# A change to a kernel

A Trainium2 kernel in raw Bass. Each change is traced through the code before it is run; then its result is given, and at the end why.

## The inputs

The reference program's inputs, by name, type and shape:

~~~text
x: float32 [2, 1024, 256]
ctx_1024: float32 [2, 64, 256]
mask_BxS2_bf1: bool [2, 64]
mask_SxS2_bk1: bool [1024, 64]
mask_BxSxS2_ik1: int32 [2, 1024, 64]
g_xattn: float32 [4]
g_ffn: float32 [4]
L0_xattn_Wq: float32 [256, 256]
L0_xattn_bq: float32 [256]
L0_xattn_Wk: float32 [256, 256]
L0_xattn_bk: float32 [256]
L0_xattn_Wv: float32 [256, 256]
L0_xattn_bv: float32 [256]
L0_xattn_Wo: float32 [256, 256]
L0_xattn_bo: float32 [256]
L0_xattn_gamma: float32 [256]
L0_xattn_beta: float32 [256]
L0_ffn_Wr: float32 [256, 8]
L0_ffn_br: float32 [8]
L0_ffn_W1: float32 [8, 256, 1024]
L0_ffn_b1: float32 [8, 1024]
L0_ffn_W2: float32 [8, 1024, 256]
L0_ffn_b2: float32 [8, 256]
L1_xattn_Wq: float32 [256, 256]
L1_xattn_bq: float32 [256]
L1_xattn_Wk: float32 [256, 256]
L1_xattn_bk: float32 [256]
L1_xattn_Wv: float32 [256, 256]
L1_xattn_bv: float32 [256]
L1_xattn_Wo: float32 [256, 256]
L1_xattn_bo: float32 [256]
L1_ffn_Wg: float32 [8, 256, 1024]
L1_ffn_Wu: float32 [8, 256, 1024]
L1_ffn_Wd: float32 [8, 1024, 256]
L2_xattn_Wq: float32 [256, 256]
L2_xattn_Wk: float32 [256, 256]
L2_xattn_Wv: float32 [256, 256]
L2_xattn_wq_h: float32 [256, 16]
L2_xattn_bq_h: float32 [16]
L2_xattn_wk_h: float32 [256, 16]
L2_xattn_bk_h: float32 [16]
L2_xattn_wv_h: float32 [256, 16]
L2_xattn_bv_h: float32 [16]
L2_xattn_Wo: float32 [256, 256]
L2_ffn_router_w: float32 [8, 256]
L2_ffn_w1: float32 [8, 256, 1024]
L2_ffn_b1: float32 [8, 1024]
L2_ffn_w2: float32 [8, 1024, 256]
L2_ffn_b2: float32 [8, 256]
L3_xattn_wq_kernel: float32 [256, 256]
L3_xattn_wq_bias: float32 [256]
L3_xattn_wk_kernel: float32 [256, 256]
L3_xattn_wk_bias: float32 [256]
L3_xattn_wv_kernel: float32 [256, 256]
L3_xattn_wv_bias: float32 [256]
L3_xattn_wo_kernel: float32 [256, 256]
L3_xattn_wo_bias: float32 [256]
L3_ffn_gate_w: float32 [256, 8]
L3_ffn_gate_b: float32 [8]
L3_ffn_w1: float32 [8, 256, 1024]
L3_ffn_b1: float32 [8, 1024]
L3_ffn_w2: float32 [8, 1024, 256]
L3_ffn_b2: float32 [8, 256]
~~~

## The kernel

This version passes the check below. Parts that the changes do not touch are left out, as marked.

~~~python
from contextlib import ExitStack
import numpy as np
import concourse.bass as bass
from concourse import mybir
ALU = mybir.AluOpType
ACT = mybir.ActivationFunctionType
AX = mybir.AxisListType
F32 = mybir.dt.float32
F32R = mybir.dt.float32r
BF16 = mybir.dt.bfloat16
U8 = mybir.dt.uint8
I32 = mybir.dt.int32
U32 = mybir.dt.uint32
P = 128
B, SEQ, D = 2, 1024, 256
S2 = 64
T = B * SEQ
NT = T // P
TB = NT // B
KD = D // P
GROUP = 4
GT = GROUP * P
NG = NT // GROUP
# ... lines 24 to 27 left out
E = 8
F = 1024
FC = F // P
# ... lines 31 to 39 stand in the diff
IR = {0: 256, 2: 384, 3: 384}
TOPK = {0: 1, 2: 1, 3: 2}
# ... lines 42 to 45 left out
PIECE = 1024
def build(nc, a, out, subs):
    with ExitStack() as ctx:
        def sb(name, shape, dt=F32, stack=ctx):
            return stack.enter_context(nc.sbuf_tensor(name, shape, dt))
        def sem(name):
            return ctx.enter_context(nc.semaphore(name))
        xs = sb("xs", [P, NT, D])
        lnx = sb("lnx", [P, NT, D])
        xT = sb("xT", [P, KD, T])
        ident = sb("ident", [P, P])
# ... lines 57 to 61 left out
        zero = sb("zero", [P, 1])
        primer = sb("primer", [P, 8])
        gates = sb("gates", [P, 8])
        gates_raw = sb("gates_raw", [P, 8])
        ctx_sb = sb("ctx_sb", [P, D])
        ctxT = sb("ctxT", [P, KD, P])
        bn = sb("bn", [P, NT, 6])
        st_sum, st_dif, st_m2, st_sq, st_var, st_std, st_rstd, st_mean = (
# ... lines 70 to 77 stand in the diff
        b1c = sb("b1c", [P, 4, E * FC])
        b2c = sb("b2c", [P, 4, E * KD])
        tri = sb("tri", [P, P], BF16)
        ones_b = sb("ones_b", [P, P], BF16)
        mask_b = sb("mask_b", [P, NT, E], BF16)
# ... lines 83 to 102 left out
        y_tok = {l: nc.dram_tensor(f"y_tok{l}", (TOPK[l] * T, D), F32, kind="Internal").ap() for l in TOPK}
# ... lines 104 to 143 left out
        with ExitStack() as a0_mem:
# ... lines 145 to 157 left out
            q_inv = asb("q_inv", [P, 2, KD, GT])
            q_o = asb("q_o", [P, KD, GT])
        xTh = sb("xTh", [P, KD, T], F32R)
        xTl = sb("xTl", [P, KD, T], F32R)
        h_act = sb("h_act", [P, 2, GT])
# ... lines 163 to 168 stand in the diff
        const_done, gates_done = sem("const_done"), sem("gates_done")
        ctx_tr, ctxT_done = sem("ctx_tr"), sem("ctxT_done")
        bn_done, var_done, std_done, ln_done = sem("bn_done"), sem("var_done"), sem("std_done"), sem("ln_done")
        tr_done, xt_done, xl_done = sem("tr_done"), sem("xt_done"), sem("xl_done")
        x_done, link_s, out_done = sem("x_done"), sem("link_s"), sem("out_done")
        a0_kv, a0_kmin, a0_kexp, a0_k, a0_kvcopy = (
            sem(f"a0_{n}") for n in ("kv", "kmin", "kexp", "k", "kvcopy"))
        a0_q, a0_r, a0_add, a0_den, a0_t, a0_num, a0_o, a0_proj, a0_res, a0_beta, a0_xb, a0_gam, std_ln = (
# ... lines 177 to 185 stand in the diff
            sem(f"m_{n}") for n in ("ptr", "pta", "ptd", "av", "rs", "oh", "otr", "ot", "proj", "bo"))
        m_tab = sem("m_tab")
        in_moe, zeroed = sem("in_moe"), sem("zeroed")
        r_logits, r_sub, r_exp, r_mask, r_rank, r_idx = (sem(f"r_{n}") for n in ("logits", "sub", "exp", "mask", "rank", "idx"))
        r_item, r_code, r_hot, r_tok, ln_kept = sem("r_item"), sem("r_code"), sem("r_hot"), sem("r_tok"), sem("ln_kept")
        x_tr, x_hi, x_lo, y_out, y_tr, y_copied = (
            sem(n) for n in ("x_tr", "x_hi", "x_lo", "y_out", "y_tr", "y_copied"))
        m_act, y_half = sem("m_act"), sem("y_half")
        x_in = [sem("x_in0"), sem("x_in1")]
# ... lines 195 to 200 stand in the diff
            return v
        block = ctx.enter_context(nc.Block())
        x_dram = a["x"].rearrange("b (t p) d -> p (b t) d", p=P)
# ... lines 204 to 210 stand in the diff
            if name in COUNTS:
                PIECES[name], _, CHUNKS[name], EXPERTS[name] = at
                at = [x + y for x, y in zip(at, COUNTS[name])]
        LOADS, at = {}, [0, 0, 0, 0]
# ... lines 215 to 221 stand in the diff
            before = [b for b in MOE if b < l]
            MC[f"ffn{l}"] = sum(ITEMS[b] * FC for b in before)
            FETCHED[l] = sum(TOPK[b] for b in before + [l])
            HOT[l] = NG * sum(TOPK[b] for b in before)
            ROW_MOVES[l] = [sum((ITEMS[b] + 1 - s) // 2 * (IR[b] // P) for b in before) for s in range(2)]
        PRIMED = 4
        WAT = {layer: i + 1 for i, layer in enumerate(l for l in (0, 1, 2, 3) if f"attn{l}" in subs)}
        MASKS = {layer: i + 1 for i, layer in enumerate(l for l in (1, 2, 3) if f"attn{l}" in subs)}
        N = {name: i for i, name in enumerate(subs)}
        @block.sync
        def _(sp):
# ... lines 233 to 239 left out
            def load_moe():
# ... lines 241 to 244 left out
                sp.dma_start(rb[:, 0, :], row(a["L0_ffn_br"], E)).then_inc(in_moe, 16)
                sp.dma_start(rb[:, 3, :], row(a["L3_ffn_gate_b"], E)).then_inc(in_moe, 16)
            def zero_outputs():
# ... lines 248 to 255 stand in the diff
                    sp.wait_ge(w_lo, PIECES[f"ffn{layer}"] + 4 * u + q + 1)
                    if q < 2:
                        sp.dma_start(wraw[:, q, :], w1.rearrange("e (k p) f -> e k p f", p=P)[e, q]).then_inc(w_in[q], 16)
                    else:
                        sp.dma_start(wraw[:, q, :].rearrange("p (c d) -> p c d", c=4),
# ... lines 261 to 266 left out
            def moe(layer):
# ... lines 268 to 278 left out
                for g in range(NG):
                    for c in range(TOPK[layer]):
                        dst = lnx if c == 0 else y_second
                        sp.dma_start(dst[:, g * GROUP:(g + 1) * GROUP, :], rows[c][:, g * GROUP:(g + 1) * GROUP, :]).then_inc(fetched[g], 16)
            def load_wat(n):
                if n > 0:
                    before = max(l for l in range(n) if f"attn{l}" in N)
# ... lines 286 to 295 left out
            def load_vectors(layer, n):
                sp.wait_ge(x_done, NT * n)
                for i, v in enumerate(("bv", "bo")):
                    sp.dma_start(brow[:, i, :], row(a[f"L{layer}_{v}"], D)).then_inc(in_bias, 16)
                for i, v in enumerate(("bq", "bk")):
                    sp.dma_start(bcol[:, KD * i:KD * (i + 1)], a[f"L{layer}_{v}"]).then_inc(in_bias, 16)
                if layer == 1:
                    sp.dma_start(mask8[:, 0:B, :], a["mask_BxS2_bf1"].rearrange("(o b) s -> o b s", o=1).to_broadcast([P, B, S2])).then_inc(in_mask, 16)
# ... lines 304 to 319 stand in the diff
                sp.dma_start(bh[:, :], a["attn2_bias"]).then_inc(in_a2, 16)
                sp.dma_start(bvh[:, :], row(a["L2_xattn_bv_h"], HD)).then_inc(in_a2, 16)
                sp.dma_start(mask8[:, :, :], a["mask_SxS2_bk1"].rearrange("(t p) s -> p t s", p=P)).then_inc(in_mask, 16)
            if "ffn0" in N:
# ... lines 324 to 326 left out
            if "ffn0" in N:
# ... lines 328 to 330 left out
                load_vectors(1, N["attn1"])
# ... lines 332 to 337 stand in the diff
            for layer in (2, 3):
                if layer == 3 and "attn3" in N:
                    load_vectors(3, N["attn3"])
                if f"ffn{layer}" in N:
                    sp.wait_ge(w_lo, PRIMED + PIECES[f"ffn{layer}"])
# ... lines 343 to 355 left out
        def _(pool):
# ... lines 357 to 384 left out
            pool.memset(primer[:, 5:6], 0.0).then_inc(y_out, PRIMED)
# ... lines 386 to 394 stand in the diff
            pool.tensor_scalar(brow0[:, 3:5, :], brow0[:, 3:5, :], gates[:, 0:1], None, ALU.mult).then_inc(a0_beta, 1)
# ... lines 396 to 400 left out
            def mha(layer, m, n):
# ... lines 402 to 413 left out
                for i in range(NT):
                    pool.tensor_tensor(xs[:, i, :], xs[:, i, :], brow[:, 2, :], ALU.add).then_inc(m_bo, 1)
                with pool.Fori(0, NT, 2) as i:
                    for j in range(2):
# ... lines 418 to 437 stand in the diff
                def lower(u, q):
                    pool.wait_ge(w_hi, PIECES[name] + 4 * u + q + 1)
                    pool.tensor_tensor(wlo[:, u % 2, q, :], wraw[:, q, :], whi[:, u % 2, q, :].bitcast(F32), ALU.subtract).then_inc(w_lo, 1)
# ... lines 441 to 463 left out
                for e in range(items):
# ... lines 465 to 474 left out
                    if low:
                        lower(e + 1, 3)
                scatter(items - 1)
            if "ffn0" in N:
                moe(0)
# ... lines 480 to 486 stand in the diff
                    pool.tensor_copy(ctxD[:, :, :, r, :], ctxT[:, :, :].rearrange("p k (b s) -> p k b s", b=B)).then_inc(a2_pool, 1)
# ... lines 488 to 495 left out
        def _(pe):
            def mm(out_, lhsT, rhs, start, stop):
                return pe.matmul(out_, lhsT, rhs, start=start, stop=stop)
# ... lines 499 to 517 left out
            def attn0():
# ... lines 519 to 527 left out
                def query(s):
# ... lines 529 to 531 left out
                    blk = slice(s * GT, (s + 1) * GT)
# ... lines 533 to 584 left out
            def mha(layer, m, n):
# ... lines 586 to 656 left out
                step(NT - 1, 1, ahead=False)
# ... lines 658 to 728 stand in the diff
                pe.wait_ge(in_moe, 16 * 11)
                def router(g):
                    pe.wait_ge(xt_done, NG * n + g + 1)
# ... lines 732 to 747 left out
                used = IR[layer] // P * items
# ... lines 749 to 762 left out
                def up(e, s, f, start=False):
                    c = CHUNKS[name] + e * FC + f
                    if f == 0:
                        pe.wait_ge(w_lo, PRIMED + PIECES[name] + 4 * e + 2)
                        pe.wait_ge(x_lo, EXPERTS[name] + e + 1)
                    if not start or f >= 2:
                        pe.wait_ge(f_lo, c - 1)
                    w = slice(f * P, (f + 1) * P)
                    tok = slice(s * GT * 2, s * GT * 2 + cap)
                    o = ps[:, f % 2, 0:cap]
                    for k in range(KD):
                        mm(o, whi[:, s, k, w], xTh[:, k, tok], k == 0, False)
                        mm(o, whi[:, s, k, w], xTl[:, k, tok], False, False)
                        last = mm(o, wlo[:, s, k, w], xTh[:, k, tok], False, k == KD - 1)
                    last.then_inc(f_up, 1)
                def down(e, s, f):
                    c = CHUNKS[name] + e * FC + f
                    if f % 4 == 0:
                        pe.wait_ge(w_lo, PRIMED + PIECES[name] + 4 * e + 3 + f // 4)
                    pe.wait_ge(f_lo, c + 1)
                    if f == 0:
                        pe.wait_ge(y_out, PRIMED + EXPERTS[name] + e - 1)
                    for d in range(KD):
                        w = slice((f % 4) * D + d * P, (f % 4) * D + (d + 1) * P)
                        q = 2 + f // 4
                        o = ps[:, 2 + 2 * s + d, 0:cap]
                        mm(o, whi[:, s, q, w], h_hi[:, f % 4, 0:cap], f == 0, False)
                        mm(o, whi[:, s, q, w], h_lo[:, f % 4, 0:cap], False, False)
                        last = mm(o, wlo[:, s, q, w], h_hi[:, f % 4, 0:cap], False, f == FC - 1)
                    last.then_inc(f_used, 1)
# ... lines 793 to 889 left out
        def _(act):
# ... lines 891 to 897 left out
            def copy_turned(n, dst, wide=False):
                for g in range(NG):
                    act.wait_ge(tr_done, NG * n + g + 1)
                    act.activation(dst[:, :, g * GT:(g + 1) * GT], ps[:, (g if wide else g % 2) * 2:(g if wide else g % 2) * 2 + 2, :],
                                   ACT.Copy).then_inc(xt_done, 1)
# ... lines 903 to 910 left out
                def copy(g):
                    act.wait_ge(tr_done, g + 1)
                    act.activation(xT[:, :, g * GT:(g + 1) * GT], ps[:, 2 + g % 2 * 2:4 + g % 2 * 2, :], ACT.Copy).then_inc(xt_done, 1)
# ... lines 914 to 954 left out
            def mha(layer, m, n):
# ... lines 956 to 991 left out
                step(NT - 2, 0, queries=False)
# ... lines 993 to 1018 stand in the diff
                func = {0: ACT.Relu, 2: ACT.Gelu, 3: ACT.Relu}[layer]
                def weights_upper(u, s, q):
                    act.wait_ge(w_in[q], 16 * (LOADS[name][q] + u + 1))
                    act.activation(whi[:, s, q, :], wraw[:, q, :], ACT.Copy).then_inc(w_hi, 1)
# ... lines 1023 to 1089 left out
        def _(dve):
# ... lines 1091 to 1190 left out
            def mha(layer, m, n):
# ... lines 1192 to 1208 left out
                if layer == 1:
                    nb = B
                    src = mask8[:, 0:B, :]
                else:
                    nb = NT
                    src = mask32[:, :, :]
# ... lines 1215 to 1261 left out
                step(NT - 1, 1, ahead=False)
# ... lines 1263 to 1311 stand in the diff
                next_stats(n, NT - 1)
            def per_token(v, k=E):
                return v.unsqueeze(2).to_broadcast([P, NT, k])
# ... lines 1315 to 1415 left out
                def lower(e, f):
                    dve.wait_ge(f_hi, CHUNKS[name] + e * FC + f + 1)
                    dve.tensor_tensor(h_lo[:, f % 4, 0:cap], ps[:, f % 2, 0:cap], h_hi[:, f % 4, 0:cap].bitcast(F32), ALU.subtract).then_inc(f_lo, 1)
# ... lines 1419 to 1539 left out
    for layer, names in ((1, "L1_xattn_b{}"), (3, "L3_xattn_w{}_bias")):
# ... lines 1541 to 1544 left out
    for layer in (0, 1):
# ... lines 1546 to 1549 left out
    for layer, (router, w, b) in {0: ("L0_ffn_Wr", "W", "b"), 2: ("L2_ffn_router_w", "w", "b"), 3: ("L3_ffn_gate_w", "w", "b")}.items():
# ... lines 1551 to 1563 left out
~~~

## The check

Each version is built for the chip and then run in the instruction-level simulator with its race detector on. The run must end, and the outputs must be finite and agree with the reference within bounds. A version can fail by a data race, a semaphore race, a deadlock, NaN or inf, wrong values, a read of memory that it has not written, or a refusal by the build. The simulator fills memory that was never written with NaN and refuses most reads of bytes that still belong to an earlier tile.

## Change 1, to the kernel above

~~~diff
--- before.py
+++ after.py
@@ -31,9 +31,18 @@
 LN_EPS = 1e-5
 BIG = 3.0e38
 MASKED = {1: -10000.0, 2: -1.0e9, 3: -1.0e9}
-HALF = F // 2
-FH = HALF // P
-UNITS = 2 * E
+FH = 4
+QUARTER = F // 4
+UNITS = 4 * E
+PAIRED = 2 * GT
+UP = {n: i + 1 for i, n in enumerate(("g2", "g5", "u2", "u5", "g1", "u1", "g3", "g6", "u3", "u6", "g7", "u7", "g4", "u4"))}
+COPY = {n: i + 1 for i, n in enumerate(("g2", "g5", "u2", "u5", "g3", "u3"))}
+SUM = {n: i + 1 for i, n in enumerate(("g11", "u11", "g12", "u12", "g22", "u22"))}
+CHUNK = {n: i + 1 for i, n in enumerate(("11", "12", "22", "21"))}
+X_OPS = {n: i for i, n in enumerate(("21", "T1", "11", "22", "T2", "T3", "T4"))}
+W_OPS = {n: i for i, n in enumerate(("11", "12", "22", "S1", "S3", "S2", "S4"))}
+PRODUCTS = {1: ("11", "11"), 2: ("12", "21"), 3: ("S4", "22"), 4: ("22", "T4"), 5: ("S1", "T1"), 6: ("S2", "T2"), 7: ("S3", "T3")}
+UP_COLS, W_COLS = 7 * 2 * P, 7 * 2 * P + 2 * D
 SLOTS = 3 * P
 CAP = {0: 256, 2: 384, 3: 320}
 ITEMS = {0: T // 256 + E - 1, 2: E, 3: E}
@@ -70,8 +79,9 @@
             sb(n, [P, NT]) for n in ("st_sum", "st_dif", "st_m2", "st_sq", "st_var", "st_std", "st_rstd", "st_mean"))
         wat = sb("wat", [P, 4, KD, D])
         wraw = sb("wraw", [P, 4, PIECE])
-        whi = sb("whi", [P, 2, 4, PIECE], F32R)
-        wlo = sb("wlo", [P, 2, 4, PIECE], F32R)
+        wsplit = sb("wsplit", [P, 16 * PIECE], F32R)
+        whi = wsplit[:, 0:8 * PIECE].rearrange("p (s q w) -> p s q w", s=2, q=4)
+        wlo = wsplit[:, 8 * PIECE:16 * PIECE].rearrange("p (s q w) -> p s q w", s=2, q=4)
         ps = ctx.enter_context(nc.psum_tensor("ps", [P, 8, 512], F32))
         wr = sb("wr", [P, 4, KD, E])
         rb = sb("rb", [P, 4, E])
@@ -163,6 +173,19 @@
         h_32 = sb("h_32", [P, 2, GT])
         h_hi = sb("h_hi", [P, FH, GT], F32R)
         h_lo = sb("h_lo", [P, FH, GT], F32R)
+        pair_w = wsplit[:, 0:4 * W_COLS].rearrange("p (s h w) -> p s h w", s=2, h=2)
+        pair_up = [[pair_w[:, z, h, 0:UP_COLS].rearrange("p (o m w) -> p o m w", o=7, m=2) for h in range(2)] for z in range(2)]
+        pair_down = [[pair_w[:, z, h, UP_COLS:W_COLS].rearrange("p (i d) -> p i d", i=2) for h in range(2)] for z in range(2)]
+        pair_x_rest = wsplit[:, 4 * W_COLS:4 * W_COLS + 6 * PAIRED].rearrange("p (h o t) -> p h o t", h=2, o=3)
+        lnx_flat = lnx[:, :, :].rearrange("p t d -> p (t d)")
+        kept23 = lnx_flat[:, 0:PAIRED].rearrange("p (m t) -> p m t", m=2)
+        x_sums = lnx_flat[:, PAIRED:3 * PAIRED].rearrange("p (o t) -> p o t", o=4)
+        kept5 = lnx_flat[:, 3 * PAIRED:4 * PAIRED].rearrange("p (m t) -> p m t", m=2)
+        zero_row = lnx_flat[:, PAIRED:PAIRED + D]
+        raw_flat = wraw[:, :, :].rearrange("p q w -> p (q w)")
+        raw_up = [raw_flat[:, z * 6 * D:z * 6 * D + 4 * D].rearrange("p (m k i w) -> p m k i w", m=2, k=KD, i=2) for z in range(2)]
+        raw_down = [raw_flat[:, z * 6 * D + 4 * D:(z + 1) * 6 * D].rearrange("p (i d) -> p i d", i=2) for z in range(2)]
+        w_sums = raw_flat[:, 12 * D:16 * D].rearrange("p (o m w) -> p o m w", o=4, m=2)
         in_ctx, in_gate = sem("in_ctx"), sem("in_gate")
         in_x = [sem(f"in_x{g}") for g in range(NG)]
         in_wat, in_bias, in_mask = sem("in_wat"), sem("in_bias"), sem("in_mask")
@@ -177,9 +200,13 @@
             sem(f"a0_{n}") for n in
             ("q", "r", "add", "den", "t", "num", "o", "proj", "res", "beta", "xb", "gam", "ln"))
         w_in = [sem(f"w_in{q}") for q in range(4)]
-        w_hi, w_lo, w_used = sem("w_hi"), sem("w_lo"), sem("w_used")
-        f_up, f_act, f_h, f_hi, f_lo, f_used, f_yevac, f_back = (
-            sem(f"f_{n}") for n in ("up", "act", "h", "hi", "lo", "used", "yevac", "back"))
+        w_hi, w_lo = sem("w_hi"), sem("w_lo")
+        f_up, f_hi, f_lo, f_used, f_back = (sem(f"f_{n}") for n in ("up", "hi", "lo", "used", "back"))
+        p_raw = [sem("p_raw0"), sem("p_raw1")]
+        p_wsum, p_whi, p_wup, p_wdown = (sem(f"p_{n}") for n in ("wsum", "whi", "wup", "wdown"))
+        p_xsum, p_xhi, p_xlo = (sem(f"p_{n}") for n in ("xsum", "xhi", "xlo"))
+        p_up, p_copy, p_sum, p_act, p_h, p_hi, p_lo, p_down, p_y = (
+            sem(f"p_{n}") for n in ("up", "copy", "sum", "act", "h", "hi", "lo", "down", "y"))
         m_kv, m_kt, m_kblk, m_q, m_qt, m_s, m_min, m_max, m_sub, m_exp = (
             sem(f"m_{n}") for n in ("kv", "kt", "kblk", "q", "qt", "s", "min", "max", "sub", "exp"))
         m_ptr, m_pta, m_ptd, m_av, m_rs, m_oh, m_otr, m_ot, m_proj, m_bo = (
@@ -195,6 +222,16 @@
         y_st = [sem("y_st0"), sem("y_st1")]
         fetched = [sem(f"fetched{g}") for g in range(NG)]
         a2_pe, a2_act, a2_dve, a2_pool, in_a2 = (sem(f"a2_{n}") for n in ("pe", "act", "dve", "pool", "in"))
+        SLOT = {"11": 0, "12": 1, "21": 2, "22": 3}
+        BACK = (1, 2, 4, 5, 0, 3, 1, 2)
+        def x_block(kj, tp):
+            k, j = int(kj[0]) - 1, int(kj[1]) - 1
+            return xT[:, k, (2 * tp + j) * GT:(2 * tp + j + 1) * GT]
+        def x_operand(half, op, tp):
+            o, cols = X_OPS[op], slice(tp * GT, (tp + 1) * GT)
+            if o < 4:
+                return (xTh, xTl)[half][:, o // 2, o % 2 * PAIRED + tp * GT:o % 2 * PAIRED + (tp + 1) * GT]
+            return pair_x_rest[:, half, o - 4, cols]
         def row(v, n):
             return v.rearrange("(o n) -> o n", o=1).to_broadcast([P, n])
         def col(v):
@@ -204,7 +241,6 @@
         BIAS = {0: 96, 1: 64, 3: 64}
         bias_at = {0: 96, 1: 160, 3: 224}
         COUNTS = {f"ffn{l}": (4 * ITEMS[l], ITEMS[l], ITEMS[l] * FC, ITEMS[l]) for l in ITEMS}
-        COUNTS["ffn1"] = (3 * UNITS, UNITS, UNITS * NG * FH, 0)
         PIECES, CHUNKS, EXPERTS = {}, {}, {}
         at = [0, 0, 0, 0]
         for name in subs:
@@ -215,7 +251,7 @@
         for name in subs:
             if name in COUNTS:
                 LOADS[name] = list(at)
-                at = [x + COUNTS[name][1] * (q < 3 or name != "ffn1") for q, x in enumerate(at)]
+                at = [x + COUNTS[name][1] for x in at]
         MOE = [l for l in (0, 2, 3) if f"ffn{l}" in subs]
         FETCHED, MC, ROW_MOVES, HOT = {}, {}, {}, {}
         for l in MOE:
@@ -248,8 +284,8 @@
                 sp.wait_ge(zeroed, 1)
                 for l in (2, 3):
                     for h in range(TOPK[l]):
-                        sp.dma_start(y_tok[l].rearrange("(h p c) d -> h p (c d)", h=TOPK[l], p=P)[h],
-                                     lnx[:, :, :].rearrange("p t d -> p (t d)")).then_inc(zeroed, 16)
+                        sp.dma_start(y_tok[l].rearrange("(h p c) d -> h p c d", h=TOPK[l], p=P)[h],
+                                     zero_row.unsqueeze(1).to_broadcast([P, T // P, D])).then_inc(zeroed, 16)
             def expert_weights(layer, e, u, pieces=range(4)):
                 w1, w2 = a[f"L{layer}_w1"], a[f"L{layer}_w2"]
                 for q in pieces:
@@ -304,16 +340,22 @@
                 else:
                     sp.dma_start(mask32[:, :, :], a["mask_BxSxS2_ik1"].rearrange("b (t p) s -> p (b t) s", p=P)).then_inc(in_mask, 16)
             def stream_ffn1():
-                with sp.Fori(0, E) as e:
-                    for half in range(2):
-                        for q, src in enumerate((a["L1_ffn_Wg"], a["L1_ffn_Wu"], a["L1_ffn_Wd"])):
-                            sp.wait_ge(w_lo, PIECES["ffn1"] + 6 * e + 3 * half + q + 2)
-                            if q < 2:
-                                sp.dma_start(wraw[:, q, :].rearrange("p (k f) -> p k f", k=KD),
-                                             src.rearrange("e (k p) (h f) -> e h p k f", p=P, h=2)[e, half]).then_inc(w_in[q], 16)
-                            else:
-                                sp.dma_start(wraw[:, q, :].rearrange("p (c d) -> p c d", c=FH),
-                                             src.rearrange("e (h c p) d -> e h p c d", h=2, p=P)[e, half]).then_inc(w_in[q], 16)
+                def load_unit(e, quarter, z):
+                    for m, src in enumerate((a["L1_ffn_Wg"], a["L1_ffn_Wu"])):
+                        sp.dma_start(raw_up[z][:, m, :, :, :].rearrange("p k i w -> p k (i w)"),
+                                     src.rearrange("e (k p) (h f) -> e h p k f", p=P, h=4)[e, quarter]).then_inc(p_raw[z], 16)
+                    sp.dma_start(raw_down[z], a["L1_ffn_Wd"].rearrange("e (h i p) d -> e h p i d", h=4, p=P)[e, quarter]).then_inc(p_raw[z], 16)
+                if "ffn0" in N:
+                    sp.wait_ge(w_lo, PRIMED + PIECES["ffn0"] + COUNTS["ffn0"][0])
+                for u in range(2):
+                    load_unit(0, u, u)
+                for u in range(2, 4):
+                    sp.wait_ge(p_wdown, u - 1)
+                    load_unit(0, u, u % 2)
+                with sp.Fori(1, E) as e:
+                    for quarter in range(4):
+                        sp.wait_ge(p_wdown, 4 * e + quarter - 1)
+                        load_unit(e, quarter, quarter % 2)
             def load_attn2(n):
                 sp.wait_ge(x_done, NT * n)
                 sp.dma_start(wh[:, :, :, :], a["attn2_heads"].rearrange("i (k p) j -> p i k j", p=P)).then_inc(in_a2, 16)
@@ -332,6 +374,7 @@
             if "ffn1" in N:
                 stream_ffn1()
                 zero_outputs()
+                sp.wait_ge(p_wdown, UNITS)
             if "attn2" in N:
                 load_wat(2)
                 load_attn2(N["attn2"])
@@ -386,9 +429,7 @@
             for s in range(2):
                 pool.dma_start(primer[0:1, 3 + s:4 + s], a["g_ffn"].rearrange("(o n) -> o n", o=1)[:, s:s + 1]).then_inc(y_st[s], 16)
             pool.memset(primer[:, 0:1], 0.0).then_inc(w_lo, PRIMED)
-            pool.memset(primer[:, 1:2], 0.0).then_inc(w_used, 2)
             pool.memset(primer[:, 2:3], 0.0).then_inc(f_used, 1)
-            pool.memset(primer[:, 6:7], 0.0).then_inc(f_yevac, 1)
             pool.wait_ge(in_bias, bias_at[0])
             pool.wait_ge(gates_done, 1)
             pool.tensor_scalar(nbcol0[:, :], bcol0[:, :], -1.0, None, ALU.mult).then_inc(a0_beta, 1)
@@ -418,20 +459,47 @@
                         pool.wait_ge(m_max, NT * m + i + j + 1)
                         pool.tensor_tensor(sc[:, j, :, :], sc[:, j, :, :], smax[:, j, :].unsqueeze(2).to_broadcast([P, H, S2]),
                                            ALU.subtract).then_inc(m_sub, 1)
-            def split(layer, ppu):
-                def unit(u, s):
-                    pool.wait_ge(w_used, u + 1)
-                    for q in range(ppu):
-                        done = PIECES[layer] + u * ppu + q + 1
-                        pool.wait_ge(w_in[q], 16 * (LOADS[layer][q] + u + 1))
-                        pool.tensor_tensor(whi[:, s, q, :], wraw[:, q, :], zero[:, :].to_broadcast([P, PIECE]), ALU.add).then_inc(w_hi, 1)
-                        pool.wait_ge(w_hi, done)
-                        pool.tensor_tensor(wlo[:, s, q, :], wraw[:, q, :], whi[:, s, q, :].bitcast(F32), ALU.subtract).then_inc(w_lo, 1)
-                pool.wait_ge(tr_done, NG * (N[layer] + 1))
-                pool.memset(lnx[:, :, :], 0.0).then_inc(zeroed, 1)
-                with pool.Fori(0, COUNTS[layer][1], 2) as u:
-                    for s in range(2):
-                        unit(u + s, s)
+            def ffn1(n):
+                def high(out_, in_, shape):
+                    return pool.tensor_tensor(out_, in_, zero[:, :].to_broadcast(shape), ALU.add)
+                def unit(u, z, start=False):
+                    pool.wait_ge(p_raw[z], 48 if start else 24 * (u - z) + 48)
+                    raw, (hi, lo), (d_hi, d_lo) = raw_up[z], pair_up[z], pair_down[z]
+                    pool.tensor_tensor(w_sums[:, 0, :, :], raw[:, :, 0, 1, :], raw[:, :, 1, 1, :], ALU.add).then_inc(p_wsum, 1)
+                    pool.tensor_tensor(w_sums[:, 1, :, :], raw[:, :, 0, 0, :], raw[:, :, 0, 1, :], ALU.subtract).then_inc(p_wsum, 1)
+                    pool.wait_ge(p_wsum, 4 * u + 1)
+                    pool.tensor_tensor(w_sums[:, 2, :, :], w_sums[:, 0, :, :], raw[:, :, 0, 0, :], ALU.subtract).then_inc(p_wsum, 1)
+                    if not start:
+                        pool.wait_ge(p_up, 28 * (u - 1))
+                    for k in range(KD):
+                        high(hi[:, k, :, :], raw[:, :, k, 0, :], [P, 2, P]).then_inc(p_whi, 1)
+                    high(hi[:, 2, :, :], raw[:, :, 1, 1, :], [P, 2, P]).then_inc(p_whi, 1)
+                    pool.wait_ge(p_wsum, 4 * u + 3)
+                    pool.tensor_tensor(w_sums[:, 3, :, :], raw[:, :, 1, 0, :], w_sums[:, 2, :, :], ALU.subtract).then_inc(p_wsum, 1)
+                    for k in range(KD):
+                        pool.wait_ge(p_whi, 5 * u + k + 1)
+                        pool.tensor_tensor(lo[:, k, :, :], raw[:, :, k, 0, :], hi[:, k, :, :].bitcast(F32), ALU.subtract).then_inc(p_wup, 1)
+                    pool.wait_ge(p_whi, 5 * u + 3)
+                    pool.tensor_tensor(lo[:, 2, :, :], raw[:, :, 1, 1, :], hi[:, 2, :, :].bitcast(F32), ALU.subtract).then_inc(p_wup, 1)
+                    pool.wait_ge(p_wsum, 4 * u + 4)
+                    high(hi[:, 3:7, :, :], w_sums[:, :, :, :], [P, 4, 2, P]).then_inc(p_whi, 1)
+                    pool.wait_ge(p_whi, 5 * u + 4)
+                    pool.tensor_tensor(lo[:, 3:7, :, :], w_sums[:, :, :, :], hi[:, 3:7, :, :].bitcast(F32), ALU.subtract).then_inc(p_wup, 1)
+                    if not start:
+                        pool.wait_ge(p_down, 4 * (u - 1))
+                    high(d_hi, raw_down[z], [P, 2, D]).then_inc(p_whi, 1)
+                    pool.wait_ge(p_whi, 5 * u + 5)
+                    pool.wait_ge(p_wup, 4 * (u + 1))
+                    pool.tensor_tensor(d_lo, raw_down[z], d_hi.bitcast(F32), ALU.subtract).then_inc(p_wdown, 1)
+                    pool.wait_ge(p_wdown, u + 1)
+                unit(0, 0, start=True)
+                pool.wait_ge(tr_done, NG * (n + 1))
+                unit(1, 1, start=True)
+                pool.wait_ge(p_xlo, 14)
+                pool.memset(zero_row, 0.0).then_inc(zeroed, 1)
+                with pool.Fori(2, UNITS, 2) as u:
+                    for z in range(2):
+                        unit(u + z, z)
             def moe(layer):
                 name = f"ffn{layer}"
                 nth, items, tiles, on_pool = MOE.index(layer), ITEMS[layer], IR[layer] // P, not LOW_ON_VECTOR[layer]
@@ -480,7 +548,7 @@
             if "attn1" in N:
                 mha(1, 0, N["attn1"])
             if "ffn1" in N:
-                split("ffn1", 3)
+                ffn1(N["ffn1"])
             if "attn2" in N:
                 pool.wait_ge(x_done, NT * N["attn2"])
                 for r in range(2):
@@ -658,71 +726,116 @@
                 turn_heads(NT - 1)
                 output(NT - 1)
             def ffn1(n):
-                shared = CHUNKS["ffn1"]
                 turn_norm(n, wide=True)
-                pe.wait_ge(xt_done, NG * n + 3)
-                pe.wait_ge(xl_done, 3)
-                def up(c, s, f, blk, start=False, left=False):
-                    if not (start and f < 2):
-                        pe.wait_ge(f_h, c - 1)
-                    tok = bass.ts(blk, GT)
-                    for q in range(2):
-                        for k in range(KD):
-                            w = slice(k * HALF + f * P, k * HALF + (f + 1) * P)
-                            o = ps[:, (f % 2) * 2 + q, :]
-                            first = mm(o, whi[:, s, q, w], xTh[:, k, tok], k == 0, False)
-                            if left and q == k == 0:
-                                first.then_inc(w_used, 1)
-                            mm(o, whi[:, s, q, w], xTl[:, k, tok], False, False)
-                            last = mm(o, wlo[:, s, q, w], xTh[:, k, tok], False, k == KD - 1)
-                    last.then_inc(f_up, 1)
-                def down(c, s, f):
-                    pe.wait_ge(f_lo, shared + c + 1)
-                    if f == 0:
-                        pe.wait_ge(f_yevac, c // FH + 1)
+                GA, GB, GC, UA, UB, UC = range(6)
+                BANK = {1: (GA, UA), 6: (GA, UA), 7: (GA, UA), 4: (GA, UA), 2: (GB, UB), 5: (GC, UC), 3: (GC, UC)}
+                def product(m, i, z, tp, fresh):
+                    w_op, x_op = PRODUCTS[i]
+                    o, w = ps[:, BANK[i][m], :], W_OPS[w_op]
+                    w_hi, w_lo = pair_up[z][0][:, w, m, :], pair_up[z][1][:, w, m, :]
+                    x_hi, x_lo = x_operand(0, x_op, tp), x_operand(1, x_op, tp)
+                    pe.matmul(o, w_hi, x_hi, start=fresh, stop=False, skip_group_check=True)
+                    pe.matmul(o, w_hi, x_lo, start=False, stop=False, skip_group_check=True)
+                    last = pe.matmul(o, w_lo, x_hi, start=False, stop=True, skip_group_check=True)
+                    last.then_inc(p_up, 1)
+                    return last
+                def down(z, j, i):
                     for d in range(KD):
-                        w = slice(f * D + d * P, f * D + (d + 1) * P)
-                        o = ps[:, 4 + d, :]
-                        mm(o, whi[:, s, 2, w], h_hi[:, f, :], f == 0, False)
-                        mm(o, whi[:, s, 2, w], h_lo[:, f, :], False, False)
-                        last = mm(o, wlo[:, s, 2, w], h_hi[:, f, :], False, f == FH - 1)
-                    last.then_inc(f_used, 1)
-                def unit(u, s, start=False):
-                    pe.wait_ge(w_lo, PRIMED + PIECES["ffn1"] + 3 * u + 2)
-                    c0 = u * (NG * FH)
-                    for f in range(FH):
-                        up(c0 + f, s, f, 0, start, left=f == 2 and not start)
-                        if f == 2:
-                            pe.wait_ge(w_lo, PRIMED + PIECES["ffn1"] + 3 * (u + 1))
-                        if f >= 2:
-                            down(c0 + f - 2, s, f - 2)
-                        elif not start:
-                            down(c0 + f - 2, 1 - s, f + 2)
-                    if start:
-                        pe.wait_ge(xt_done, NG * (n + 1))
-                        pe.wait_ge(xl_done, NG)
-                    with pe.Fori(1, NG) as blk:
-                        for f in range(FH):
-                            c = c0 + blk * FH + f
-                            up(c, s, f, blk)
-                            down(c - 2, s, (f + 2) % FH)
-                unit(0, 0, start=True)
-                with pe.Fori(1, UNITS - 1, 2) as u:
-                    unit(u, 1)
-                    unit(u + 1, 0)
-                unit(UNITS - 1, 1)
-                last_c = UNITS * NG * FH
-                down(last_c - 2, 1, FH - 2)
-                down(last_c - 1, 1, FH - 1)
-                pe.wait_ge(f_yevac, UNITS * NG + 1)
-                for i in range(NT):
-                    if i >= 4:
-                        pe.wait_ge(x_done, NT * n + i - 3)
+                        o, w = ps[:, 6 + d, :], slice(d * P, (d + 1) * P)
+                        mm(o, pair_down[z][0][:, i, w], h_hi[:, 2 * i + j, :], i == 0, False)
+                        mm(o, pair_down[z][0][:, i, w], h_lo[:, 2 * i + j, :], False, False)
+                        last = mm(o, pair_down[z][1][:, i, w], h_hi[:, 2 * i + j, :], False, i == 1)
+                    return last
+                def group(u, z, tp, first=False, fresh_x=False):
+                    G = 2 * u + tp
+                    before = 1 - z if tp == 0 else z
+                    pe.wait_ge(p_wup, 4 * (u + 1))
+                    def need_x(op):
+                        if fresh_x:
+                            pe.wait_ge(p_xlo, 7 * tp + X_OPS[op] + 1)
+                    need_x("21")
+                    product(0, 2, z, tp, True)
+                    need_x("T1")
+                    product(0, 5, z, tp, True)
+                    if first:
+                        pe.wait_ge(xt_done, NG * n + 3)
+                    product(1, 2, z, tp, True)
+                    product(1, 5, z, tp, True)
+                    need_x("11")
+                    if not first:
+                        pe.wait_ge(p_act, 4 * G)
+                    product(0, 1, z, tp, True)
+                    if not first:
+                        pe.wait_ge(p_h, 4 * G)
+                    product(1, 1, z, tp, True)
+                    if not first:
+                        if tp == 0:
+                            pe.wait_ge(p_wdown, u)
+                        else:
+                            pe.wait_ge(p_wdown, u + 1)
+                        pe.wait_ge(p_lo, 4 * G)
+                        if fresh_x:
+                            pe.wait_ge(xt_done, NG * (n + 1))
+                        else:
+                            pe.wait_ge(p_y, 2 * (G - 1))
+                        for i in range(2):
+                            last = down(before, 0, i)
+                        last.then_inc(p_down, 1)
+                    need_x("22")
+                    pe.wait_ge(p_copy, 6 * G + COPY["g5"])
+                    product(0, 3, z, tp, False)
+                    need_x("T2")
+                    pe.wait_ge(p_sum, 6 * G + SUM["g11"])
+                    product(0, 6, z, tp, False)
+                    pe.wait_ge(p_copy, 6 * G + COPY["u5"])
+                    product(1, 3, z, tp, False)
+                    pe.wait_ge(p_sum, 6 * G + SUM["u11"])
+                    product(1, 6, z, tp, False)
+                    if not first:
+                        pe.wait_ge(p_y, 2 * G - 1)
+                        down(before, 1, 0)
+                    need_x("T3")
+                    pe.wait_ge(p_sum, 6 * G + SUM["g12"])
+                    product(0, 7, z, tp, False)
+                    pe.wait_ge(p_sum, 6 * G + SUM["u12"])
+                    product(1, 7, z, tp, False)
+                    if not first:
+                        last = down(before, 1, 1)
+                        last.then_inc(p_down, 1)
+                    need_x("T4")
+                    pe.wait_ge(p_sum, 6 * G + SUM["g22"])
+                    product(0, 4, z, tp, False)
+                    pe.wait_ge(p_sum, 6 * G + SUM["u22"])
+                    product(1, 4, z, tp, False)
+                group(0, 0, 0, first=True, fresh_x=True)
+                group(0, 0, 1, fresh_x=True)
+                group(1, 1, 0)
+                group(1, 1, 1)
+                with pe.Fori(2, UNITS, 2) as u:
+                    for z in range(2):
+                        for tp in range(2):
+                            group(u + z, z, tp)
+                G = 2 * UNITS - 1
+                def back(i, bank, at):
                     for d in range(KD):
-                        last = pe.transpose(ps[:, i % 4, d * P:(d + 1) * P], xT[:, d, i * P:(i + 1) * P], ident[:, :])
-                        if i == d == 0:
-                            last.then_inc(w_used, 1)
+                        last = pe.transpose(ps[:, bank, at * D + d * P:at * D + (d + 1) * P], xT[:, d, i * P:(i + 1) * P], ident[:, :])
                     last.then_inc(f_back, 1)
+                pe.wait_ge(p_y, 2 * G)
+                for i in range(2 * GROUP):
+                    back(i, BACK[i // 2], i % 2)
+                pe.wait_ge(p_lo, 4 * (G + 1))
+                for j in range(2):
+                    if j == 1:
+                        pe.wait_ge(p_y, 2 * G + 1)
+                    for i in range(2):
+                        last = down(1, j, i)
+                    last.then_inc(p_down, 1)
+                for i in range(2 * GROUP, 3 * GROUP):
+                    back(i, BACK[i // 2], i % 2)
+                pe.wait_ge(p_y, 2 * G + 2)
+                pe.wait_ge(x_done, NT * n + GROUP)
+                for i in range(3 * GROUP, NT):
+                    back(i, BACK[i // 2], i % 2)
             def moe(layer, n):
                 name = f"ffn{layer}"
                 nth, cap, items, tiles = MOE.index(layer), CAP[layer], ITEMS[layer], IR[layer] // P
@@ -993,26 +1106,80 @@
                 step(NT - 1, 1, queries=False, more=False)
                 heads(NT - 1)
             def ffn1(n):
-                shared = CHUNKS["ffn1"]
                 std(n)
-                copy_turned(n, xTh, wide=True)
-                def silu(c, f):
-                    act.wait_ge(f_up, shared + c + 1)
-                    act.activation(h_act[:, f % 2, :], ps[:, (f % 2) * 2, :], ACT.Silu).then_inc(f_act, 1)
-                def upper(c, f):
-                    act.wait_ge(f_h, c + 1)
-                    act.wait_ge(f_used, shared + c - FH + 2)
-                    act.activation(h_hi[:, f, :], h_32[:, f % 2, :], ACT.Copy).then_inc(f_hi, 1)
-                for f in range(FH):
-                    silu(f, f)
-                    if f > 0:
-                        act.wait_ge(f_h, f)
-                        act.activation(h_hi[:, f - 1, :], h_32[:, (f - 1) % 2, :], ACT.Copy).then_inc(f_hi, 1)
-                with act.Fori(1, UNITS * NG) as blk:
-                    for f in range(FH):
-                        silu(blk * FH + f, f)
-                        upper(blk * FH + f - 1, (f - 1) % FH)
-                upper(UNITS * NG * FH - 1, FH - 1)
+                act.preload_act_table(ACT.Silu)
+                def copy(g):
+                    act.wait_ge(tr_done, NG * n + g + 1)
+                    act.activation(xT[:, :, g * GT:(g + 1) * GT], ps[:, 2 * g:2 * g + 2, :], ACT.Copy).then_inc(xt_done, 1)
+                def x_high(op, tp):
+                    if op[0] == "T":
+                        act.wait_ge(p_xsum, 4 * tp + int(op[1]))
+                        src = x_sums[:, int(op[1]) - 1, :]
+                    else:
+                        act.wait_ge(xt_done, NG * n + 2 * tp + int(op[1]))
+                        src = x_block(op, tp)
+                    act.activation(x_operand(0, op, tp), src, ACT.Copy).then_inc(p_xhi, 1)
+                def keep(G, m, i):
+                    name = "gu"[m] + str(i)
+                    act.wait_ge(p_up, 14 * G + UP[name])
+                    if i == 3:
+                        act.wait_ge(p_sum, 6 * G + SUM["gu"[m] + "11"])
+                    dst = (kept5 if i == 5 else kept23)[:, m, :]
+                    act.activation(dst, ps[:, 3 * m + (1 if i == 2 else 2), :], ACT.Copy).then_inc(p_copy, 1)
+                def silu(G, c):
+                    if c == "21":
+                        act.wait_ge(p_up, 14 * G + UP["g4"])
+                        src = ps[:, 0, :]
+                    else:
+                        act.wait_ge(p_sum, 6 * G + SUM["g" + c])
+                        src = h_act[:, c == "12", :]
+                    act.activation(h_act[:, c in ("12", "21"), :], src, ACT.Silu).then_inc(p_act, 1)
+                def high(G, c):
+                    act.wait_ge(p_h, 4 * G + CHUNK[c])
+                    act.activation(h_hi[:, SLOT[c], :], h_32[:, c in ("12", "21"), :], ACT.Copy).then_inc(p_hi, 1)
+                def group(G, first=False, x_next=False):
+                    if not first:
+                        act.wait_ge(p_sum, 6 * G)
+                    keep(G, 0, 2)
+                    keep(G, 0, 5)
+                    keep(G, 1, 2)
+                    keep(G, 1, 5)
+                    silu(G, "11")
+                    if x_next:
+                        for op in ("21", "T1", "11", "22"):
+                            x_high(op, 1)
+                    if not first:
+                        act.wait_ge(p_down, 2 * G - 1)
+                    high(G, "11")
+                    keep(G, 0, 3)
+                    keep(G, 1, 3)
+                    silu(G, "12")
+                    if x_next:
+                        for op in ("T2", "T3", "T4"):
+                            x_high(op, 1)
+                    silu(G, "22")
+                    if not first:
+                        act.wait_ge(p_down, 2 * G)
+                    high(G, "12")
+                    high(G, "22")
+                    silu(G, "21")
+                    high(G, "21")
+                copy(0)
+                copy(1)
+                x_high("21", 0)
+                x_high("T1", 0)
+                copy(2)
+                x_high("11", 0)
+                x_high("22", 0)
+                copy(3)
+                for op in ("T2", "T3", "T4"):
+                    x_high(op, 0)
+                group(0, first=True, x_next=True)
+                for G in range(1, 4):
+                    group(G)
+                with act.Fori(4, 2 * UNITS, 2) as G:
+                    for tp in range(2):
+                        group(G + tp)
             def moe(layer, n):
                 name = f"ffn{layer}"
                 nth, cap, items, tiles = MOE.index(layer), CAP[layer], ITEMS[layer], IR[layer] // P
@@ -1263,49 +1430,105 @@
                 residual(NT - 1)
                 next_stats(n, NT - 1)
             def ffn1(n):
-                shared = CHUNKS["ffn1"]
                 norm(n)
-                for g in range(NG):
-                    dve.wait_ge(xt_done, NG * n + g + 1)
-                    tok = slice(g * GT, (g + 1) * GT)
-                    dve.tensor_tensor(xTl[:, :, tok], ps[:, 2 * g:2 * g + 2, :], xTh[:, :, tok].bitcast(F32),
-                                      ALU.subtract).then_inc(xl_done, 1)
-                def product(c, f, start=False):
-                    dve.wait_ge(f_act, c + 1)
-                    if not start:
-                        dve.wait_ge(f_hi, shared + c - 1)
-                        dve.wait_ge(f_lo, shared + c - 1)
-                    dve.tensor_tensor(h_32[:, f % 2, :], h_act[:, f % 2, :], ps[:, (f % 2) * 2 + 1, :], ALU.mult).then_inc(f_h, 1)
-                def lower(c, f):
-                    dve.wait_ge(f_hi, shared + c + 1)
-                    dve.tensor_tensor(h_lo[:, f, :], h_32[:, f % 2, :], h_hi[:, f, :].bitcast(F32), ALU.subtract).then_inc(f_lo, 1)
-                def add_up(blk, first=False):
-                    dve.wait_ge(f_used, shared + blk * FH + FH + 1)
-                    dve.wait_ge(f_yevac, blk + 1)
-                    tok = bass.ts(blk % NG, GT)
-                    if first:
-                        dve.tensor_copy(xT[:, :, tok], ps[:, 4:6, :]).then_inc(f_yevac, 1)
-                        return
-                    dve.tensor_tensor(xT[:, :, tok], xT[:, :, tok], ps[:, 4:6, :], ALU.add).then_inc(f_yevac, 1)
-                for f in range(FH):
-                    product(f, f, start=f < 2)
-                    if f > 0:
-                        lower(f - 1, f - 1)
-                def block_steps(blk, first=False):
-                    for f in range(FH):
-                        product(blk * FH + f, f)
-                        lower(blk * FH + f - 1, (f - 1) % FH)
-                        if f == 1:
-                            add_up(blk - 1, first)
-                for blk in range(1, NG + 1):
-                    block_steps(blk, first=True)
-                with dve.Fori(NG + 1, UNITS * NG) as blk:
-                    block_steps(blk)
-                lower(UNITS * NG * FH - 1, FH - 1)
-                add_up(UNITS * NG - 1)
+                def x_sum(i, tp):
+                    lhs, rhs = {1: (x_block("12", tp), x_block("11", tp)), 2: (x_block("22", tp), x_sums[:, 0, :]),
+                                3: (x_block("22", tp), x_block("12", tp)), 4: (x_block("21", tp), x_sums[:, 1, :])}[i]
+                    if i in (2, 4):
+                        dve.wait_ge(p_xsum, 4 * tp + i - 1)
+                    dve.tensor_tensor(x_sums[:, i - 1, :], lhs, rhs, ALU.subtract).then_inc(p_xsum, 1)
+                def x_low(op, tp):
+                    dve.wait_ge(p_xhi, 7 * tp + X_OPS[op] + 1)
+                    src = x_sums[:, int(op[1]) - 1, :] if op[0] == "T" else x_block(op, tp)
+                    dve.tensor_tensor(x_operand(1, op, tp), src, x_operand(0, op, tp).bitcast(F32), ALU.subtract).then_inc(p_xlo, 1)
+                def add(G, c, m):
+                    name = "gu"[m] + c
+                    last = {"11": "1", "12": "6", "22": "7"}[c]
+                    dve.wait_ge(p_up, 14 * G + UP["gu"[m] + last])
+                    if c != "22":
+                        dve.wait_ge(p_copy, 6 * G + COPY["gu"[m] + {"11": "2", "12": "3"}[c]])
+                    kept = (kept5 if c == "22" else kept23)[:, m, :]
+                    dst = (h_act, h_32)[m][:, c == "12", :]
+                    dve.tensor_tensor(dst, ps[:, 3 * m, :], kept, ALU.add).then_inc(p_sum, 1)
+                def product(G, c):
+                    dve.wait_ge(p_act, 4 * G + CHUNK[c])
+                    z = c in ("12", "21")
+                    if c == "21":
+                        dve.wait_ge(p_up, 14 * G + UP["u4"])
+                        u = ps[:, 3, :]
+                    else:
+                        dve.wait_ge(p_sum, 6 * G + SUM["u" + c])
+                        u = h_32[:, z, :]
+                    dve.tensor_tensor(h_32[:, z, :], h_act[:, z, :], u, ALU.mult).then_inc(p_h, 1)
+                def lower(G, c):
+                    dve.wait_ge(p_hi, 4 * G + CHUNK[c])
+                    dve.tensor_tensor(h_lo[:, SLOT[c], :], h_32[:, c in ("12", "21"), :], h_hi[:, SLOT[c], :].bitcast(F32),
+                                      ALU.subtract).then_inc(p_lo, 1)
+                def add_up(G, tp, j, fresh=False):
+                    dve.wait_ge(p_down, 2 * G + j + 1)
+                    blk = slice((2 * tp + j) * GT, (2 * tp + j + 1) * GT)
+                    if fresh:
+                        dve.tensor_copy(xT[:, :, blk], ps[:, 6:8, :]).then_inc(p_y, 1)
+                    else:
+                        dve.tensor_tensor(xT[:, :, blk], xT[:, :, blk], ps[:, 6:8, :], ALU.add).then_inc(p_y, 1)
+                def group(G, tp, first=False, fresh=False, x_next=False):
+                    if not first:
+                        dve.wait_ge(p_lo, 4 * G)
+                    add(G, "11", 0)
+                    add(G, "11", 1)
+                    product(G, "11")
+                    if x_next:
+                        dve.wait_ge(xt_done, NG * (n + 1))
+                        for i in range(4):
+                            x_sum(i + 1, 1)
+                    if not first:
+                        add_up(G - 1, 1 - tp, 0, fresh)
+                    if x_next:
+                        for op in ("21", "T1", "11", "22"):
+                            x_low(op, 1)
+                    lower(G, "11")
+                    add(G, "12", 0)
+                    add(G, "12", 1)
+                    product(G, "12")
+                    dve.wait_ge(p_lo, 4 * G + 1)
+                    add(G, "22", 0)
+                    add(G, "22", 1)
+                    product(G, "22")
+                    if x_next:
+                        for op in ("T2", "T3", "T4"):
+                            x_low(op, 1)
+                    if not first:
+                        add_up(G - 1, 1 - tp, 1, fresh)
+                    lower(G, "12")
+                    lower(G, "22")
+                    dve.wait_ge(p_lo, 4 * G + 2)
+                    product(G, "21")
+                    lower(G, "21")
+                dve.wait_ge(xt_done, NG * n + 2)
+                x_sum(1, 0)
+                x_low("21", 0)
+                x_sum(2, 0)
+                x_low("T1", 0)
+                x_low("11", 0)
+                dve.wait_ge(xt_done, NG * n + 3)
+                x_sum(3, 0)
+                x_low("22", 0)
+                x_sum(4, 0)
+                for op in ("T2", "T3", "T4"):
+                    x_low(op, 0)
+                dve.wait_ge(p_xlo, 7)
+                group(0, 0, first=True, x_next=True)
+                group(1, 1, fresh=True)
+                group(2, 0, fresh=True)
+                group(3, 1)
+                with dve.Fori(4, 2 * UNITS, 2) as G:
+                    for tp in range(2):
+                        group(G + tp, tp)
                 for i in range(NT):
+                    if i in (3, 6):
+                        add_up(2 * UNITS - 1, 1, i // 6)
                     dve.wait_ge(f_back, i + 1)
-                    dve.scalar_tensor_tensor(out=xs[:, i, :], in0=ps[:, i % 4, 0:D], scalar=gates[:, 5:6], in1=xs[:, i, :],
+                    dve.scalar_tensor_tensor(out=xs[:, i, :], in0=ps[:, BACK[i // 2], i % 2 * D:(i % 2 + 1) * D], scalar=gates[:, 5:6], in1=xs[:, i, :],
                                              op0=ALU.mult, op1=ALU.add).then_inc(x_done, 1)
                     if i > 0:
                         next_stats(n, i - 1)
~~~

### Trace

**Step 1, the hunks.**
- Constants: `UNITS` becomes 32; order maps `UP`, `COPY`, `SUM`, `CHUNK`, `X_OPS`, `W_OPS`, `PRODUCTS` appear.
- `whi`/`wlo` become views of one `wsplit` (16384 columns).
- Views: `pair_w` and `pair_x_rest` in `wsplit`; `kept23`, `x_sums`, `kept5`, `zero_row` in `lnx`; `raw_up`, `raw_down`, `w_sums` in `wraw`.
- Semaphores: `w_used`, `f_act`, `f_h`, `f_yevac` go; the `p_*` family arrives. `COUNTS["ffn1"]` goes.
- SP: zero source, `load_unit` stream, final `p_wdown` wait.
- Pool: primers removed; `split` replaced by `ffn1`.
- PE, ACT, DVE: new seven-product `ffn1`, banks 0-5 for products, 6-7 for down, and packed transposes by `BACK`.

**Step 2, space.** `W_COLS` = 1792 + 512 = 2304; 4 × 2304 = 9216, plus 6 × 1024 = 15360, inside 16384. `lnx_flat` has 4096: 1024 + 2048 + 1024. `raw_flat`: two units of 1536, then `w_sums` 3072:4096. All fit, with no SBUF growth.

**Step 3, algebra.** Does the signed sum work? `x_sum(4)` gives X21 − T2, the negative of the usual T4, so product 4 is added. Bank GA runs P1, P1+P6, +P7, +P4, which is C21. GC holds P5, then P5+P3. C11 = P1 + kept P2; C12 = (P1+P6) + (P5+P3); C22 = (P1+P6+P7) + kept P5. The weight sums are S1 = A21+A22, S3 = A11−A21, S2 = S1−A11, S4 = A12−S2, stored in `W_OPS` order S1, S3, S2, S4. Correct.

**Step 4, accumulation bits.** `product(m, 3, ..., False)` adds into GC after product 5 started it. The Trainium skill's PSUM page says bits stay set until a clearing matmul on that bank and quadrant. Only products 1, 2 and 5 start, in banks 0/3, 1/4 and 2/5, and down starts in 6/7. No foreign clear falls between.

**Step 5, Pool and SP.** Unit 0: `p_raw0` 48. Unit 2: `24 * (u - z) + 48` = 96, the second load. Unit 31, z=1: 768 = 16 × 48. The load of unit U waits `p_wdown` U−1, so unit U−2 has been read. Per unit `p_wsum` gains 4, `p_whi` 5, `p_wup` 4. Refill waits `p_up` 28(u−1) and `p_down` 4(u−1), both meaning unit u−2 is consumed. The Pool page warns that consecutive instructions do not order the cores; each read of a sum follows its own `p_wsum` wait. First load into `wraw` waits on all `ffn0` `w_lo`.

**Step 6, `lnx` overlay.** Does `x_sum(1,0)` overwrite untransposed rows? It covers columns 1024:1536, tiles 4-5, and waits `xt_done` 2. Sums 3 and 4 cover tiles 8-11 and wait 3. `kept5` covers tiles 12-15; ACT writes it after `copy(3)`. `zero_row` is cleared after `p_xlo` 14, beyond every read of `x_sums`. Whether a later `lnx` write waits for the zeroing DMAs stands in left-out lines; the DMA count is unchanged.

**Step 7, first group.** PE bank 1 and bank 2 starts follow `p_xlo`, which implies `xt_done` 2; banks 4 and 5 wait `xt_done` 3; banks 6-7 wait 4. ACT and DVE use the same `X_OPS` order. For tp=1, ACT's T1 waits `p_xsum` 5, supplied by DVE after `product(G,"11")`; T2-T4 precede ACT's `silu(22)`, which DVE awaits, yet their sums already exist. No cycle.

**Step 8, middle group, G=10.** Product order on PE equals `UP`. Starting product 1 in GA waits `p_act` 40; UA waits `p_h` 40. The new GC start is protected because product 7 waited `SUM["g12"]`, which waited `COPY["g3"]`. Down j=0 waits `p_lo` 40 and `p_y` 18, then `p_down` becomes 19; DVE adds it, `p_y` 19; down j=1 waits 19. ACT `high(G,"11")` waits 19, `high(G,"12")` waits 20. Each is issued before the waits that depend on it. `h_32[0]` reuse waits `p_lo` 41; `h_32[1]` waits 42; `h_act[1]` reuse follows ACT's `p_h` wait for "12".

**Step 9, xT accumulation.** G=1 and G=2 on DVE pass `fresh=True`, writing blocks 0-3 from groups 0 and 1. G=3 adds group 2 to blocks 0-1. Each block is written before being added to.

**Step 10, tail.** `G` = 63, `p_y` 126 finishes blocks 0-1; eight transposes go to banks 1, 2, 4, 5. Tiles 8-11 read block 2 after `p_y` 127; tiles 12-15 wait 128 and `x_done`. DVE performs the two remaining adds at i=3 and i=6 with `p_down` 127 and 128, both issued by PE before their consumers.
Question: may `back(1)` write bank 1 columns 256:512 while DVE reads columns 0:256 after `f_back` 1? No semaphore orders this pair. The PSUM page calls same bank and quadrant overlap a collision even at disjoint columns. In time, DVE still has lower 12, lower 22, product 21 and lower 21 after `p_y` 126, several microseconds with ACT steps between, while PE runs the eight tile transposes. Tiles 8-11 are likewise followed by a long `add_up` and two tile steps. Bytes are disjoint, but a conflict by ordering alone stays open.

**Step 11, legality and later layers.** `high` uses `zero[:, :].to_broadcast([P, 2, P])`, a rank-two source against rank three and four; printed precedents have equal rank. The Trainium skill does not say whether it builds. Pool touches no PSUM; VectorE takes one PSUM tensor per instruction. MoE counters lose `ffn1` shares in `PIECES`, `CHUNKS`, `LOADS` and in the increments alike. `sp.wait_ge(p_wdown, UNITS)` protects `wraw` before `ffn2`.

**Step 12, weighing.** Arithmetic, counts and lifetimes close. The riskiest new access is the DVE read of half a bank beside the next transpose; its bytes are disjoint, and the remaining group work keeps it later in time, though nothing orders it. The broadcast rank is a smaller risk. The forecast is a pass, with a data race (bank conflict) as the main alternative.

Verdict before the run: it passes the check (chance of passing: 66 in 100).

### Result

The version failed with a data race.

~~~text
PsumBankConflict: PSUM bank conflict (core 0): DVE READ(ps) and the earlier PE WRITE(ps) both use PSUM bank 1, partitions 0-31, and nothing orders them: the earlier instruction is PE instruction #6490 and engine DVE is only synchronized with PE instructions through #6488.
Prior Instruction I-3498 :  PE Matmult out=[dt.float32@ps_set+896:[[4096, 128], [1, 128]]] in=[dt.float32@ident_set:[[128, 128], [1, 128]], dt.float32@xT_set+2176:[[4096, 128], [1, 128]]] start_tensor_calc=True stop_tensor_calc=True is_transpose=True tile_size=(128, 128) tile_position=(0, 0)  update:S[f_back]++1
Current Instruction I-9047 : DVE TensorScalarPtr wait:S[f_back]>=1 out=[dt.float32@xs_set:[[4096, 128], [1, 256]]] in=[dt.float32@ps_set+512:[[4096, 128], [1, 256]], dt.float32@gates_set+5:[[8, 128], [1, 1]], dt.float32@xs_set:[[4096, 128], [1, 256]]] op0=AluOpType.mult reverse0=False op1=AluOpType.add reverse1=False apply_transpose=False is_tensor_scalar_addr=False is_scalar_tensor_tensor=True is_tensor_tensor_scan=False negate_second_output=False  update:S[x_done]++1
~~~

## Trying a fix

Step 10 left this pair open: PE's write at `ps_set+896` is tile 1's second transpose, DVE's read at `ps_set+512` is tile 0, both bank 1. `f_back` 1 covers only tile 0. Every `BACK` pair needs a wait for both its tiles.

~~~diff
--- before.py
+++ after.py
@@ -1528,5 +1528,5 @@
                     if i in (3, 6):
                         add_up(2 * UNITS - 1, 1, i // 6)
-                    dve.wait_ge(f_back, i + 1)
+                    dve.wait_ge(f_back, i // 2 * 2 + 2)
                     dve.scalar_tensor_tensor(out=xs[:, i, :], in0=ps[:, BACK[i // 2], i % 2 * D:(i % 2 + 1) * D], scalar=gates[:, 5:6], in1=xs[:, i, :],
                                              op0=ALU.mult, op1=ALU.add).then_inc(x_done, 1)
~~~

Waiting for 2, 4, up to 16 orders both transposes of a bank before either read. Banks 1 and 2 are reused only after `x_done` shows tiles 0-3 read. PE needs no read of a pair to finish that pair, so no cycle arises, and no count changes. The remaining risk lies after this tail: left-out waits on `zeroed`, and reuse of `wsplit` and `wraw` by `ffn2`, which the first stop may have hidden. Chance of passing: 84 in 100.

The patched version passed the check.

The run confirms that waiting for both transposes of a pair removes the reported bank conflict, and that the kernel then passes to its end; the patched version was not run on a chip. The patch cures the fault: the order it adds is the missing one. It gives up DVE reading a pair's first tile while PE still transposes the second. Waits for odd tiles keep their old values, and packing and `BACK` stay.

## Why change 1 failed

The deciding rule comes from the Trainium skill's PSUM page: two engines on one bank and 32-partition quadrant must be ordered, even at disjoint columns.

The old code used `ps[:, i % 4, ...]`, one tile per bank, so a wait for `f_back` at `i + 1` covered the whole bank, and `x_done` stood before reuse.

On a chip a real overlap raises `PSUM_COLLISION` and can corrupt the read. DVE still has group work left while PE transposes, so whether the two would overlap is not run.

The trace in hindsight. Step 10 found the exact pair and wrote "No semaphore orders this pair"; step 12 then set it aside because "the remaining group work keeps it later in time". Elapsed time is not an order. The check runs a race detector, and the result counts this bank conflict as a data race, so the open question should have decided the forecast.

Step 12's "counts and lifetimes close" is false for one count: `f_back` at `i + 1` is one short for the first tile of most pairs, because it does not cover the second tile's transposes into the same bank.

Step 11's doubt over `zero[:, :].to_broadcast([P, 2, P])` is unfounded for this builder: the kernel built and ran, and the patched version keeps the line.

To carry over. When a change packs two results into one PSUM bank, check every access by one engine, reads included, against every access by another in the same bank and 32-partition quadrant. Either the reader waits for the write, or the write waits for the read. Disjoint columns or expected timing do not replace that order.
